# Set of engines held to program order during the attention and gated-projection section

A Trainium2 kernel in Tile, reviewed for correctness before it was run.

## The reference

~~~python
import numpy as np
import jax
import jax.numpy as jnp
def _softmax(x, axis=-1):
    return jax.nn.softmax(x, axis=axis)
def _gelu(x):
    return jax.nn.gelu(x, approximate=True)
def _silu(x):
    return jax.nn.silu(x)
def _sigmoid(x):
    return jax.nn.sigmoid(x)
def _layernorm(x, axis=-1, eps=1e-05):
    m = jnp.mean(x, axis=axis, keepdims=True)
    v = jnp.var(x, axis=axis, keepdims=True)
    return (x - m) / jnp.sqrt(v + eps)
def _scatter_add(tgt, idx, src, axis=0):
    return tgt.at[idx].add(src)
def _segment_sum(src, seg, n):
    return jax.ops.segment_sum(src, seg, n)
kernel_name = 'mk_prb_d1_jaxref_r8_c0c512'
def setup_inputs(seed: int=0):
    np.random.seed(seed)
    _w = jnp.asarray
    def _L0_attn_setup():
        import jax, jax.numpy as jnp
        import numpy as np
        BATCH, SEQ, HIDDEN = (2, 512, 512)
        HEADS, HEAD_DIM, BLOCK = (32, 128, 32)
        LAYER_IDX, N_LAYERS = (1, 32)
        EPS = 1e-05
        def _decays():
            base = 1.0 / 2.0 ** (8.0 / HEADS)
            exponent = jnp.arange(HEADS, dtype=jnp.float32) + 1.0
            factor = 1.0 - LAYER_IDX / (N_LAYERS - 1 + 1e-05) + 1e-05
            slope = (base ** exponent * factor)[:, None, None]
            r = jnp.arange(BLOCK, dtype=jnp.float32) + 1.0
            q_decay = jnp.exp(-slope * r[:, None])
            k_decay = jnp.exp(-slope * (BLOCK - r)[:, None])
            diff = r[:, None] - r[None, :]
            diag = slope[None] * diff[None, None]
            diag = jnp.where(diag >= 0, -diag, -jnp.inf)
            diag_decay = jnp.exp(diag)
            block_decay = jnp.exp(-slope * BLOCK)
            return (q_decay, k_decay, diag_decay, block_decay)
        key = jax.random.key(seed)
        ks = jax.random.split(key, 5)
        s = 0.02
        return {'hidden_states': jax.random.normal(ks[0], (BATCH, SEQ, HIDDEN), jnp.float32), 'qkv_w': jax.random.normal(ks[1], (3 * HEADS * HEAD_DIM, HIDDEN), jnp.float32) * s, 'out_w': jax.random.normal(ks[2], (HIDDEN, HEADS * HEAD_DIM), jnp.float32) * s, 'gate_w': jax.random.normal(ks[3], (HEADS * HEAD_DIM, HIDDEN), jnp.float32) * s, 'norm_w': jnp.ones((HEADS * HEAD_DIM,), jnp.float32)}
    _L0_attn_in = _L0_attn_setup()
    def _L0_ffn_setup():
        import jax, jax.numpy as jnp
        import numpy as np
        R = 16
        NUM_EXPERTS = 8
        TOP_K = 2
        LORA_ALPHA = 32
        SCALING = LORA_ALPHA / R
        key = jax.random.key(seed)
        ks = jax.random.split(key, 6)
        d_in, d_out = (512, 512)
        x = jax.random.normal(ks[0], (4, 256, d_in), dtype=jnp.float32)
        W_base = jax.random.normal(ks[1], (d_out, d_in), dtype=jnp.float32) * 0.02
        b_base = jax.random.normal(ks[2], (d_out,), dtype=jnp.float32) * 0.02
        W_router = jax.random.normal(ks[3], (NUM_EXPERTS, d_in), dtype=jnp.float32) * 0.01
        A = jax.random.normal(ks[4], (NUM_EXPERTS, R, d_in), dtype=jnp.float32) * 0.02
        B = jax.random.normal(ks[5], (NUM_EXPERTS, d_out, R), dtype=jnp.float32) * 0.02
        return {'x': x, 'W_base': W_base, 'b_base': b_base, 'W_router': W_router, 'A': A, 'B': B}
    _L0_ffn_in = _L0_ffn_setup()
    _d = {'L0_attn_hidden_states': _L0_attn_in['hidden_states'], 'L0_attn_qkv_w': _L0_attn_in['qkv_w'], 'L0_attn_out_w': _L0_attn_in['out_w'], 'L0_attn_gate_w': _L0_attn_in['gate_w'], 'L0_attn_norm_w': _L0_attn_in['norm_w'], 'L0_ffn_W_base': _L0_ffn_in['W_base'], 'L0_ffn_b_base': _L0_ffn_in['b_base'], 'L0_ffn_W_router': _L0_ffn_in['W_router'], 'L0_ffn_A': _L0_ffn_in['A'], 'L0_ffn_B': _L0_ffn_in['B']}
    _x0 = _d['L0_attn_hidden_states']
    _d['L0_attn_hidden_states'] = jax.random.normal(jax.random.fold_in(jax.random.key(seed), 1), (2, 512, 512), dtype=_x0.dtype)
    del _x0
    return _d
def reference(L0_attn_hidden_states, L0_attn_qkv_w, L0_attn_out_w, L0_attn_gate_w, L0_attn_norm_w, L0_ffn_W_base, L0_ffn_b_base, L0_ffn_W_router, L0_ffn_A, L0_ffn_B):
    def _L0_attn_ref(hidden_states, qkv_w, out_w, gate_w, norm_w):
        import jax, jax.numpy as jnp
        import numpy as np
        BATCH, SEQ, HIDDEN = (2, 512, 512)
        HEADS, HEAD_DIM, BLOCK = (32, 128, 32)
        LAYER_IDX, N_LAYERS = (1, 32)
        EPS = 1e-05
        def _decays():
            base = 1.0 / 2.0 ** (8.0 / HEADS)
            exponent = jnp.arange(HEADS, dtype=jnp.float32) + 1.0
            factor = 1.0 - LAYER_IDX / (N_LAYERS - 1 + 1e-05) + 1e-05
            slope = (base ** exponent * factor)[:, None, None]
            r = jnp.arange(BLOCK, dtype=jnp.float32) + 1.0
            q_decay = jnp.exp(-slope * r[:, None])
            k_decay = jnp.exp(-slope * (BLOCK - r)[:, None])
            diff = r[:, None] - r[None, :]
            diag = slope[None] * diff[None, None]
            diag = jnp.where(diag >= 0, -diag, -jnp.inf)
            diag_decay = jnp.exp(diag)
            block_decay = jnp.exp(-slope * BLOCK)
            return (q_decay, k_decay, diag_decay, block_decay)
        b, s, _ = hidden_states.shape
        h, d, bs = (HEADS, HEAD_DIM, BLOCK)
        nb = s // bs
        q_decay, k_decay, diag_decay, block_decay = _decays()
        qkv = jax.nn.silu(hidden_states @ qkv_w.T)
        qkv = qkv.reshape(b, s, h, 3, d)
        q = jnp.moveaxis(qkv[:, :, :, 0], 2, 1)
        k = jnp.moveaxis(qkv[:, :, :, 1], 2, 1)
        v = jnp.moveaxis(qkv[:, :, :, 2], 2, 1)
        def to_blocks(x):
            return jnp.moveaxis(x.reshape(b, h, nb, bs, d), 2, 0)
        qb, kb, vb = (to_blocks(q), to_blocks(k), to_blocks(v))
        def step(kv, blk):
            cq, ck, cv = blk
            scores = jnp.einsum('bhnd,bhmd->bhnm', cq, ck) * diag_decay
            intra = jnp.einsum('bhnm,bhmd->bhnd', scores, cv)
            inter = jnp.einsum('bhnd,bhde->bhne', cq * q_decay, kv)
            kv_next = kv * block_decay + jnp.einsum('bhnd,bhne->bhde', ck * k_decay, cv)
            return (kv_next, intra + inter)
        kv0 = jnp.zeros((b, h, d, d), hidden_states.dtype)
        _, out_blocks = jax.lax.scan(step, kv0, (qb, kb, vb))
        attn = jnp.moveaxis(out_blocks, 0, 2)
        attn = attn.reshape(b, h, s, d).transpose(0, 2, 1, 3).reshape(b, s, h * d)
        xf = attn.astype(jnp.float32)
        xf = xf * jax.lax.rsqrt(jnp.mean(xf * xf, axis=-1, keepdims=True) + EPS)
        normed = norm_w * xf.astype(attn.dtype)
        gate = jax.nn.sigmoid(hidden_states @ gate_w.T)
        return gate * normed @ out_w.T
    def _L0_ffn_ref(x, W_base, b_base, W_router, A, B):
        import jax, jax.numpy as jnp
        import numpy as np
        R = 16
        NUM_EXPERTS = 8
        TOP_K = 2
        LORA_ALPHA = 32
        SCALING = LORA_ALPHA / R
        orig_shape = x.shape
        d_in = x.shape[-1]
        x_flat = x.reshape(-1, d_in)
        logits = x_flat @ W_router.T
        probs = jax.nn.softmax(logits, axis=-1)
        topk_probs, topk_idx = jax.lax.top_k(probs, TOP_K)
        topk_probs = topk_probs / jnp.sum(topk_probs, axis=-1, keepdims=True)
        onehot = jax.nn.one_hot(topk_idx, NUM_EXPERTS, dtype=x.dtype)
        combine = jnp.einsum('nk,nke->ne', topk_probs, onehot)
        h = jnp.einsum('nd,erd->ner', x_flat, A)
        hw = h * combine[:, :, None]
        expert_out = jnp.einsum('ner,eor->no', hw, B) * SCALING
        base_out = x_flat @ W_base.T + b_base
        out = base_out + expert_out
        return out.reshape(*orig_shape[:-1], W_base.shape[0])
    x = L0_attn_hidden_states
    xn = _layernorm(x, axis=-1)
    x = x + _L0_attn_ref(xn, L0_attn_qkv_w, L0_attn_out_w, L0_attn_gate_w, L0_attn_norm_w) + _L0_ffn_ref(xn, L0_ffn_W_base, L0_ffn_b_base, L0_ffn_W_router, L0_ffn_A, L0_ffn_B)
    return x
_drawn_inputs = setup_inputs
def setup_inputs(seed=0):
    import zlib
    import numpy as np
    out = dict(_drawn_inputs(seed))
    spreads = {'L0_attn_norm_w': (1.0, 0.2)}
    factors = {'L0_ffn_b_base': 3.786}
    for name, (base, spread) in spreads.items():
        noise = np.random.default_rng([zlib.crc32(name.encode()), seed]).standard_normal(out[name].shape)
        drawn = base * np.exp(spread * noise) if base else spread * noise
        out[name] = jnp.asarray(drawn.astype(out[name].dtype))
    for name, factor in factors.items():
        out[name] = (out[name] * factor).astype(out[name].dtype)
    return out
~~~

## The kernel before

This version passed the check below.

~~~python
from collections import defaultdict
from contextlib import ExitStack
import numpy as np
import concourse.bass as bass
import concourse.tile as tile
from concourse import mybir
from concourse._compat import with_exitstack
from concourse.masks import make_identity
F32 = mybir.dt.float32
AF = mybir.ActivationFunctionType
ALU = mybir.AluOpType
AX = mybir.AxisListType
PSUM = bass.MemoryType.PSUM
DRAM = bass.MemoryType.DRAM
P = 128
B, S, HID = 2, 512, 512
H, D = 32, 128
KC = HID // P
TB = S // P
NT = B * TB
HG = 4
NG = H // HG
NP = H // 2
NE, R = 8, 16
ER = NE * R
SCALING = 32 / R
EPS = 1e-5
LOWEST = -3.0e38
SLOPE = (1 / 2 ** (8 / H)) ** (np.arange(H) + 1.0) * (1.0 - 1 / (32 - 1 + 1e-5) + 1e-5)
BLOCK_DECAY = [float(x) for x in np.exp(-SLOPE * P).astype(np.float32)]
@with_exitstack
def attn_moe_kernel(ctx: ExitStack, tc: tile.TileContext, x, qk_w, v_w, gate_w, out_w, norm_w,
                    decay, base_w, base_b, router_a_w, lora_b, out):
    nc = tc.nc
    dram = ctx.enter_context(tc.tile_pool(name="dram", bufs=1, space=DRAM))
    keep = ctx.enter_context(tc.tile_pool(name="keep", bufs=1))
    ps = ctx.enter_context(tc.tile_pool(name="ps", bufs=1, space=PSUM))
    attention = ctx.enter_context(ExitStack())
    work = attention.enter_context(tc.tile_pool(name="work", bufs=1))
    projections = ctx.enter_context(ExitStack())
    def right(name):
        return projections.enter_context(tc.tile_pool(name=name, bufs=1, side="right"))
    seeded = [ps.tile([P, 512], F32, tag=f"sd{i}", name=f"sd{i}") for i in range(3)]
    banks = {"fr": 2, "sc": 2, "at": 1}
    def bank(tag):
        return ps.tile([P, 512], F32, tag=tag, name=f"ps_{tag}", bufs=banks[tag])
    RING = {"qk": (2, 5), "v": (1, 5), "gate": (1, 3), "scores": (1, 3), "gT": (1, 2), "sq": (1, 1)}
    def ring(tag, shape=None):
        n, bufs = RING[tag]
        return work.tile(shape or [P, n * 512], F32, tag=tag, name=tag, bufs=bufs)
    def mm(o, lhsT, rhs, start, stop):
        nc.tensor.matmul(o, lhsT, rhs, start=start, stop=stop)
    ssq = [keep.tile([P, S], F32, tag=f"ssq{b}", name=f"ssq{b}") for b in range(B)]
    ident = keep.tile([P, P], F32, tag="ident", name="ident")
    ones = keep.tile([P, 1], F32, tag="ones", name="ones")
    nw = keep.tile([P, H], F32, tag="nw", name="nw")
    g_kept = [dram.tile([P, 2, 2, B, S // 2], F32, tag=f"g_kept{p}", name=f"g_kept{p}") for p in range(NP)]
    v_kept, gate_kept = ([dram.tile([P, 2, HG, B, S], F32, tag=f"{n}_kept{i}", name=f"{n}_kept{i}")
                          for i in range(NG // 2)] for n in ("v", "gate"))
    x_kept, x_base = (dram.tile([P, NT, HID], F32, tag=n, name=n) for n in ("x_kept", "x_base"))
    routed = dram.tile([P, NT, NE + ER], F32, tag="routed", name="routed")
    def inv_sqrt(sp, mean_sq, n, name, scale=None):
        a = sp.tile([P, n], F32, tag=f"{name}a", name=f"{name}a")
        y = sp.tile([P, n], F32, tag=f"{name}y", name=f"{name}y")
        z = sp.tile([P, n], F32, tag=f"{name}z", name=f"{name}z")
        if scale is None:
            nc.vector.tensor_scalar_add(a, mean_sq, EPS)
        else:
            nc.vector.tensor_scalar(a, mean_sq, scale, EPS, ALU.mult, ALU.add)
        nc.scalar.activation(z, a, AF.Sqrt)
        nc.vector.reciprocal(y, z)
        nc.vector.tensor_tensor(z, y, y, ALU.mult)
        nc.vector.tensor_tensor(z, z, a, ALU.mult)
        nc.vector.tensor_scalar(z, z, -0.5, 1.5, ALU.mult, ALU.add)
        nc.vector.tensor_tensor(y, y, z, ALU.mult)
        return y
    xs = right("xs")
    aw = right("aw")
    VG = 2 * (NG // 2)
    NSET = VG + NG
    blocks, sums2, operand = {}, {}, {}
    def kind(n):
        return 2 if n >= VG else n % 2
    def load_block(n, fo, ko):
        t = blocks[n, fo, ko] = aw.tile([P, 2, 2, 256], F32, tag="raw", name="raw", bufs=5)
        ks = slice(2 * ko, 2 * ko + 2)
        for i in range(2):
            if kind(n) == 0:
                nc.sync.dma_start(t[:, i], v_w[n - n % 2 + i][:, ks, fo * 256 : (fo + 1) * 256])
            elif kind(n) == 1:
                h = 4 * (n - n % 2) + 4 * i + 2 * fo
                nc.sync.dma_start(t[:, i], gate_w[h : h + 2, :, ks, :].rearrange("f p k d -> p f (k d)"))
            else:
                nc.sync.dma_start(t[:, :, i, :],
                                  qk_w[4 * (n - VG) + 2 * fo + i][:, :, ks, :].rearrange("p u k d -> p u (k d)"))
    def inner(n, block, fi, ki):
        x_, y_ = (ki, fi) if kind(n) == 0 else (fi, ki)
        return block[:, :, x_, y_ * P : (y_ + 1) * P]
    def encode(n, q):
        def outer(k, a, b, op):
            t = sums2[n, k] = aw.tile([P, 2, 2, 256], F32, tag="s", name="s", bufs=3)
            nc.gpsimd.tensor_tensor(t, a, b, op)
        b = {(i, j): blocks.get((n, i, j)) for i in range(2) for j in range(2)}
        if q == 6:
            outer(1, b[1, 0], b[1, 1], ALU.add)
            yield
            outer(2, sums2[n, 1], b[0, 0], ALU.subtract)
            yield
        elif q == 7:
            outer(3, b[0, 0], b[1, 0], ALU.subtract)
        elif q == 3:
            t = sums2[n, 4] = sums2[n, 2]
            nc.gpsimd.tensor_tensor(t, b[0, 1], t, ALU.subtract)
        for _ in range(1 if q == 6 else 3):
            yield
        block = {1: b[0, 0], 2: b[0, 1], 3: sums2.get((n, 4)), 4: b[1, 1], 5: sums2.get((n, 1)),
                 6: sums2.get((n, 2)), 7: sums2.get((n, 3))}[q]
        a11, a12, a21, a22 = (inner(n, block, i, j) for i in range(2) for j in range(2))
        e = aw.tile([P, 4, 2, P], F32, tag="e", name="e", bufs=3)
        nc.gpsimd.tensor_tensor(e[:, 0], a21, a22, ALU.add)
        yield
        nc.gpsimd.tensor_tensor(e[:, 1], e[:, 0], a11, ALU.subtract)
        yield
        nc.gpsimd.tensor_tensor(e[:, 2], a11, a21, ALU.subtract)
        yield
        nc.gpsimd.tensor_tensor(e[:, 3], a12, e[:, 1], ALU.subtract)
        operand[n, q] = {1: a11, 2: a12, 3: e[:, 3], 4: a22, 5: e[:, 0], 6: e[:, 1], 7: e[:, 2]}
    rounds = []
    for n in range(NSET):
        start = {0: [(0, 1), (1, 1), (0, 6)], 1: [(0, 4), (1, 6)]}.get(n, [(n, 1), (n - 1, 4), (n, 6)])
        rounds += start + [(n, q) for q in (2, 5, 7, 3)]
    rounds.append((NSET - 1, 4))
    xnT = xs.tile([P, KC, S], F32, tag="xnT", name="xnT")
    b22 = xs.tile([P, 2, S], F32, tag="b22", name="b22")
    xsum = [xs.tile([P, 2, S], F32, tag=f"xsum{i}", name=f"xsum{i}") for i in range(4)]
    xt = [xs.tile([P, 4, S // 2], F32, tag=f"xt{q}", name=f"xt{q}") for q in range(1, 8)]
    b11, b21 = xnT[:, 0:2], xnT[:, 2:4]
    b12 = ring("qk", [P, 2, S])
    with tc.tile_pool(name="setup", bufs=1, side="right") as sp:
        x_sb = [sp.tile([P, HID], F32, tag=f"x{t}", name=f"x{t}") for t in range(NT)]
        make_identity(nc, ident)
        nc.gpsimd.memset(ones, 1.0)
        wra = sp.tile([P, KC, NE + ER], F32, tag="wra", name="wra")
        wbase = sp.tile([P, KC, HID], F32, tag="wbase", name="wbase")
        for t in range(NT):
            nc.sync.dma_start(x_sb[t], x[t * P : (t + 1) * P, :])
            if t == 2:
                nc.sync.dma_start(wra, router_a_w)
        load_block(0, 0, 0)
        nc.sync.dma_start(wbase, base_w)
        for fo, ko in ((1, 0), (1, 1), (0, 1)):
            load_block(0, fo, ko)
        load_block(1, 0, 0)
        nc.sync.dma_start(nw, norm_w)
        for i in range(2):
            for _ in encode(*rounds[i]):
                pass
        nc.gpsimd.tensor_scalar(nw, nw, 0.5, None, ALU.mult)
        def tokens(t, c):
            b, tt = divmod(t, TB)
            of = slice(tt * P, (tt + 1) * P)
            return xnT[:, c, of] if b == 0 else b12[:, c, of] if c < 2 else b22[:, c - 2, of]
        ra_sb = sp.tile([P, NT, NE + ER], F32, tag="ra_sb", name="ra_sb")
        stats = sp.tile([P, NT, 6], F32, tag="stats", name="stats")
        mv = sp.tile([P, NT, 2], F32, tag="mv", name="mv")
        for g, ts in enumerate(((0,), (1, 2), (3, 4, 5), (6, 7))):
            for t in ts:
                nc.vector.bn_stats(stats[:, t, :], x_sb[t])
                nc.vector.bn_aggr(mv[:, t, :], stats[:, t, :])
            rstd = inv_sqrt(sp, mv[:, ts[0] : ts[-1] + 1, 1], len(ts), f"ln{g}")
            for i, t in enumerate(ts):
                b, tt = divmod(t, TB)
                of = slice(tt * P, (tt + 1) * P)
                xn = ring("gate")
                nc.vector.tensor_scalar(xn, x_sb[t], mv[:, t, 0:1], rstd[:, i : i + 1],
                                        ALU.subtract, ALU.mult)
                tp = bank("fr")
                for c in range(KC):
                    nc.tensor.transpose(tp[:, c * P : (c + 1) * P], xn[:, c * P : (c + 1) * P], ident)
                tp = tp.rearrange("p (c s) -> p c s", c=KC)
                if b == 0:
                    nc.scalar.copy(xnT[:, :, of], tp)
                else:
                    nc.scalar.copy(b12[:, :, of], tp[:, 0:2])
                    nc.scalar.copy(b22[:, :, of], tp[:, 2:4])
                ra = bank("sc")
                for c in range(KC):
                    mm(ra[:, : NE + ER], tokens(t, c), wra[:, c, :], c == 0, c == KC - 1)
                nc.scalar.copy(ra_sb[:, t, :], ra[:, : NE + ER])
        nc.sync.dma_start(routed, ra_sb)
        nc.vector.tensor_tensor(xsum[0], b12, b11, ALU.subtract)
        nc.vector.tensor_tensor(xsum[1], b22, xsum[0], ALU.subtract)
        nc.vector.tensor_tensor(xsum[2], b22, b12, ALU.subtract)
        nc.vector.tensor_tensor(xsum[3], b21, xsum[1], ALU.subtract)
        xo = dict(zip(range(1, 8), (b11, b21, b22, xsum[3], xsum[0], xsum[1], xsum[2])))
        HB = S // 2
        for q in (1, 6, 2, 5, 7, 3, 4):
            i11, i12, i21, i22 = (xo[q][:, c, j * HB : (j + 1) * HB] for c in range(2) for j in range(2))
            t = xt[q - 1]
            nc.vector.tensor_tensor(t[:, 0], i12, i11, ALU.subtract)
            nc.vector.tensor_tensor(t[:, 1], i22, t[:, 0], ALU.subtract)
            nc.vector.tensor_tensor(t[:, 2], i22, i12, ALU.subtract)
            nc.vector.tensor_tensor(t[:, 3], i21, t[:, 1], ALU.subtract)
        for t in range(NT):
            bp = seeded[t % 3]
            for c in range(KC):
                mm(bp, tokens(t, c), wbase[:, c, :], c == 0, c == KC - 1)
            o = ring("scores")
            nc.scalar.copy(o, bp)
            nc.sync.dma_start(x_base[:, t, :], o)
    aw2 = right("aw2")
    state_of = {}
    outer_sums = {}
    def temp(tag):
        return aw2.tile([P, 512], F32, tag=tag, name=tag, bufs=1 if tag.endswith("2") else 2)
    def inner_product(o, r, i, first):
        n, q = rounds[r]
        a = operand[n, q][i]
        x_ = {1: xo[q][:, 0, :HB], 2: xo[q][:, 1, :HB], 3: xo[q][:, 1, HB:], 4: xt[q - 1][:, 3],
              5: xt[q - 1][:, 0], 6: xt[q - 1][:, 1], 7: xt[q - 1][:, 2]}[i]
        for u in range(2):
            if kind(n) == 0:
                nc.tensor.matmul(o.rearrange("p (g j d) -> p j g d", g=2, j=2)[:, u], x_[:, u * P : (u + 1) * P],
                                 a, start=first and u == 0, stop=True, skip_group_check=True)
            else:
                nc.tensor.matmul(o[:, u * HB : (u + 1) * HB], a[:, u], x_, start=first and u == 0, stop=True,
                                 skip_group_check=True)
    ADDED = {1: [(None, "x1")], 6: [("x1", "u2")], 5: [("u2", "u4")], 7: [("u2", "u3"), ("u4", (1, 1))],
             2: [("x1", (0, 0))], 3: [("u4", (0, 1))], 4: [("u3", (1, 0))]}
    qk = {}
    def place(n, fo, to, ij):
        fi, ti = divmod(ij, 2)
        if kind(n) < 2:
            return ring("v")
        item = 4 * (n - VG) + 2 * fo + fi, to
        if item not in qk:
            qk[item] = ring("qk", [P, 2, S])
        return qk[item][:, :, ti * HB : (ti + 1) * HB]
    def result(n, fo, to, ij, v):
        fi, ti = divmod(ij, 2)
        if kind(n) == 1:
            nc.scalar.activation(v, v, AF.Tanh, scale=0.5)
        else:
            nc.scalar.activation(v, v, AF.Silu)
        if kind(n) < 2:
            kept = (v_kept, gate_kept)[kind(n)][n // 2]
            nc.sync.dma_start(kept[:, :, 2 * fo + fi, to, ti * HB : (ti + 1) * HB],
                              v.rearrange("p (u y) -> p u y", u=2))
        elif ij in (1, 2):
            complete((4 * (n - VG) + 2 * fo + fi, to))
    def after(r, i):
        n, q = rounds[r]
        st = state_of[r]
        adds = ADDED[q]
        def put(ij, v, more):
            for (_, to), t in zip(adds, more):
                new = isinstance(to, str)
                o = outer_sums[n, to][ij] if new else place(n, *to, ij)
                def halves(t):
                    return t.rearrange("p (u y) -> p u y", u=2) if len(o.shape) == 3 else t
                if t is None:
                    nc.scalar.copy(o, v)
                else:
                    nc.vector.tensor_tensor(o, halves(v), halves(t), ALU.add)
                if not new:
                    result(n, *to, ij, o)
        def addends(ij):
            return [outer_sums[n, src][ij] if src else None for src, _ in adds]
        def taken(tag, v, ij):
            got = []
            for j, t in enumerate(addends(ij)):
                o = temp(tag + "2" * j)
                if t is None:
                    nc.scalar.copy(o, v)
                else:
                    nc.vector.tensor_tensor(o, v, t, ALU.add)
                got.append(o)
            return got
        if i == 1:
            st["pb"] = seeded[0]
            nc.scalar.copy(st["pb"], st["pa"])
        elif i == 5:
            if len(adds) == 1:
                st["y"] = taken("y", st["pc"], 3)
            else:
                st["y"] = temp("y")
                nc.scalar.copy(st["y"], st["pc"])
        elif i == 2:
            put(0, st["pa"], addends(0))
        elif i == 6:
            st["pd"] = seeded[1 + r % 2]
            nc.scalar.copy(st["pd"], st["pb"])
            st["w"] = taken("w", st["pb"], 1)
        elif i == 3:
            put(1, st["pc"], st["w"])
        elif i == 7:
            if len(adds) == 1:
                put(3, st["pd"], st["y"])
            else:
                c = temp("w2")
                nc.vector.tensor_tensor(c, st["pd"], st["y"], ALU.add)
                put(3, c, addends(3))
        elif i == 4:
            put(2, st["pd"], addends(2))
    moe = {}
    def route():
        f = work.tile([P, 4, NT, NE], F32, tag="squares", name="squares", bufs=2)
        g = work.tile([P, 8, NT], F32, tag="kd", name="kd", bufs=2)
        lg, prio, hit1, hit2 = (f[:, i] for i in range(4))
        c1, m2, c2, w1, w2 = (g[:, i] for i in range(5))
        hl = moe["hl"] = ring("qk", [P, NT, NE, R])
        nc.sync.dma_start(lg, routed[:, :, :NE])
        nc.sync.dma_start(hl, routed[:, :, NE:].rearrange("p t (e r) -> p t e r", e=NE))
        for e in range(NE):
            nc.gpsimd.memset(prio[:, :, e : e + 1], float(NE - e))
        def wide(v):
            return v.unsqueeze(2).to_broadcast([P, NT, NE])
        def largest(m, c, hit):
            nc.vector.tensor_reduce(m, lg, AX.X, ALU.max)
            nc.vector.tensor_tensor(hit, lg, wide(m), ALU.is_equal)
            nc.vector.tensor_tensor(hit, hit, prio, ALU.mult)
            nc.vector.tensor_reduce(c, hit, AX.X, ALU.max)
            nc.vector.tensor_tensor(hit, hit, wide(c), ALU.is_equal)
        m1 = temp("w")[:, :NT]
        largest(m1, c1, hit1)
        nc.vector.scalar_tensor_tensor(lg, hit1, LOWEST, lg, ALU.mult, ALU.add)
        largest(m2, c2, hit2)
        nc.vector.tensor_tensor(w2, m1, m2, ALU.subtract)
        nc.scalar.activation(w2, w2, AF.Tanh, scale=0.5)
        nc.vector.tensor_scalar(w1, w2, SCALING / 2, SCALING / 2, ALU.mult, ALU.add)
        nc.vector.tensor_scalar(w2, w2, -SCALING / 2, SCALING / 2, ALU.mult, ALU.add)
        nc.vector.tensor_tensor(hit1, hit1, wide(w1), ALU.mult)
        nc.vector.tensor_tensor(hit2, hit2, wide(w2), ALU.mult)
        nc.vector.tensor_tensor(hit1, hit1, hit2, ALU.add)
        hl = hl.rearrange("p t e r -> p (t e) r")
        nc.vector.tensor_tensor(hl, hl, hit1.rearrange("p t e -> p (t e)").unsqueeze(2).to_broadcast([P, NT * NE, R]),
                                ALU.mult)
    def transpose_experts():
        hT = moe["hT"] = ring("qk", [P, NT, P])
        moe["wlb"], moe["bias"] = ring("scores"), ring("scores")
        nc.sync.dma_start(moe["wlb"], lora_b)
        nc.sync.dma_start(moe["bias"], base_b.partition_broadcast(P))
        for q in range(2):
            tp = bank("at")
            for i in range(4):
                nc.tensor.transpose(tp[:, i * P : (i + 1) * P],
                                    moe["hl"][:, q * 4 + i].rearrange("p e r -> p (e r)"), ident)
            nc.scalar.copy(hT[:, 4 * q : 4 * q + 4, :], tp.rearrange("p (t n) -> p t n", t=4))
    def experts(t):
        o, x_ = ring("gate"), ring("gate")
        nc.sync.dma_start(o, x_base[:, t, :])
        nc.sync.dma_start(x_, x[t * P : (t + 1) * P, :])
        nc.gpsimd.tensor_tensor(o, o, moe["bias"], ALU.add)
        nc.gpsimd.tensor_tensor(o, o, x_, ALU.add)
        lp = bank("at")
        mm(lp, moe["hT"][:, t, :], moe["wlb"], True, True)
        nc.vector.tensor_tensor(o, o, lp, ALU.add)
        nc.sync.dma_start(x_kept[:, t, :], o)
    later = defaultdict(list)
    ready = {}
    items = []
    now = [0]
    seen = set()
    def complete(item):
        items.append(item)
        g = running[len(items) - 1] = attend(*item)
        ready[len(items) - 1] = now[0] + 4
        for slots in (2, 3, 6):
            later[now[0] + slots].append(g)
    def attend(head, b):
        s_, u, f = head // 8, head // HG % 2, head % HG
        q, k = qk[head, b][:, 0], qk.pop((head, b))[:, 1]
        squares = work.tile([P, 4, TB - 1, 32], F32, tag="squares", name="squares", bufs=2)
        nc.vector.transpose(squares.rearrange("p c j d -> p j c d"), k[:, : (TB - 1) * P])
        yield
        kept = dram.tile([P, 4, TB - 1, 32], F32, tag="k_kept", name="k_kept", bufs=3)
        nc.sync.dma_start(kept, squares)
        mask = work.tile([P, 2, P], F32, tag="mask", name="mask", bufs=3)
        nc.sync.dma_start(mask[:, 0, :], decay[head][:, :P])
        nc.sync.dma_start(mask[:, 1, :], decay[head][P - 1, P : 2 * P].partition_broadcast(P))
        yield
        kt = work.tile([P, 4, TB - 1, 32], F32, tag="kt", name="kt", bufs=2)
        for c in range(4):
            nc.sync.dma_start(kt[32 * c : 32 * c + 32], kept[:, c].rearrange("(a i) j d -> i a j d", a=4))
        v = ring("v")
        nc.sync.dma_start(v, v_kept[s_][:, u, f, b, :])
        yield
        pc = bank("sc")
        for j in range(TB):
            mm(pc[:, j * P : (j + 1) * P], k[:, j * P : (j + 1) * P], q[:, j * P : (j + 1) * P], True, True)
        sc = ring("scores", [P, TB, P])
        nc.vector.tensor_tensor(sc, pc.rearrange("p (j n) -> p j n", j=TB),
                                mask[:, 0, :].unsqueeze(1).to_broadcast([P, TB, P]), ALU.mult)
        qd = work.tile([P, TB - 1, P], F32, tag="qd", name="qd", bufs=3)
        nc.gpsimd.tensor_tensor(qd, q[:, P:].rearrange("p (j n) -> p j n", j=TB - 1),
                                mask[:, 1, :].unsqueeze(1).to_broadcast([P, TB - 1, P]), ALU.mult)
        gate = ring("gate")
        nc.sync.dma_start(gate, gate_kept[s_][:, u, f, b, :])
        yield
        kd = work.tile([P, TB - 1, P], F32, tag="kd", name="kd", bufs=2)
        nc.scalar.activation(kd.rearrange("p j (a d) -> p a j d", a=4), kt, AF.Copy,
                             scale=mask[:, 0, P - 1 : P])
        yield
        pu = bank("sc")
        for j in range(TB - 1):
            mm(pu[:, j * P : (j + 1) * P], kd[:, j, :], v[:, j * P : (j + 1) * P], True, True)
        state = work.tile([P, TB - 1, D], F32, tag="state", name="state", bufs=2)
        nc.vector.tensor_copy(state[:, 0, :], pu[:, :P])
        for j in range(1, TB - 1):
            nc.vector.scalar_tensor_tensor(state[:, j, :], state[:, j - 1, :], BLOCK_DECAY[head],
                                           pu[:, j * P : (j + 1) * P], ALU.mult, ALU.add)
        yield
        pa = bank("at")
        for j in range(TB):
            o = pa[:, j * P : (j + 1) * P]
            mm(o, v[:, j * P : (j + 1) * P], sc[:, j, :], True, j == 0)
            if j:
                mm(o, state[:, j - 1, :], qd[:, j - 1, :], False, True)
        if b not in seen:
            seen.add(b)
            nc.scalar.activation(ssq[b], pa, AF.Square)
        else:
            sq = ring("sq")
            nc.scalar.activation(sq, pa, AF.Square)
            nc.gpsimd.tensor_tensor(ssq[b], ssq[b], sq, ALU.add)
        gT = ring("gT")
        nc.vector.scalar_tensor_tensor(gT, gate, 1.0, pa, ALU.add, ALU.mult)
        yield
        nc.sync.dma_start(g_kept[head // 2][:, :, head % 2, b, :], gT.rearrange("p (f s) -> p f s", f=2))
        yield
    running = {}
    ITEMS = H * B
    def stages():
        for i in range(ITEMS + 2):
            if i < ITEMS:
                while i not in ready or ready[i] > now[0]:
                    yield None
                next(running[i])
            if 1 <= i <= ITEMS:
                next(running[i - 1])
            if i < ITEMS:
                yield True
            if 1 <= i <= ITEMS:
                next(running[i - 1])
                yield True
            if i >= 2:
                next(running[i - 2])
                later[now[0] + 2].append(running[i - 2])
                yield True
    stage = stages()
    SLOTS = ((0, 1), (0, 5), (0, 2), (1, 7), (0, 6), (0, 3), (1, 4))
    credit = 0.0
    in_order = ctx.enter_context(ExitStack())
    for k in range(7 * len(rounds) + 7):
        now[0] = k
        r0, m = divmod(k, 7)
        if m == 0:
            if r0 < len(rounds) and rounds[r0] == (VG, 1):
                in_order.enter_context(tc.manual_schedule(engines={getattr(mybir.EngineType, e) for e in (
                    "PE", "Activation", "DVE", "Pool")}))
            if r0 == 2:
                route()
            if r0 == 5:
                transpose_experts()
            if r0 in range(8, 8 + 3 * NT, 3):
                experts((r0 - 8) // 3)
            if r0 + 2 < len(rounds):
                coming = encode(*rounds[r0 + 2])
            if r0 < len(rounds):
                n, q = rounds[r0]
                state_of[r0] = {}
                for _, to in ADDED[q]:
                    if to == "u3":
                        outer_sums[n, to] = outer_sums[n, "u2"]
                    elif isinstance(to, str):
                        if (n, q) == (1, 1):
                            t = [ring("qk", [P, 2, 512]) for _ in range(2)]
                            outer_sums[n, to] = [t[ij // 2][:, ij % 2] for ij in range(4)]
                        else:
                            t = aw2.tile([P, 4, 512], F32, tag="sum", name="sum", bufs=3)
                            outer_sums[n, to] = [t[:, ij] for ij in range(4)]
                if n + 1 < NSET:
                    for fo, ko in {5: ((0, 0),), 7: ((1, 0), (1, 1)), 3: ((0, 1),)}.get(q, ()):
                        if (n + 1, fo, ko) not in blocks:
                            load_block(n + 1, fo, ko)
        for g in later.pop(k, ()):
            next(g)
        back, i = SLOTS[m]
        r = r0 - back
        if 0 <= r < len(rounds):
            st = state_of[r]
            if i in (1, 5):
                st["pa" if i == 1 else "pc"] = bank("fr" if kind(rounds[r][0]) == 2 or i == 1 else "sc")
            inner_product(st[{1: "pa", 2: "pa", 5: "pc", 3: "pc", 6: "pb", 7: "pd", 4: "pd"}[i]], r, i, i in (1, 5))
            after(r, i)
        if r0 + 2 < len(rounds):
            next(coming, None)
        if items:
            credit = min(credit + 24 / 49, 1.5)
            if credit >= 1 and next(stage):
                credit -= 1
    projections.close()
    HT, HO = S // 2, HID // 2
    gated_pool = right("gated_pool")
    w_o, gated, gsum, wsum = {}, {}, {}, {}
    FIRST, LAST = (1, 6, 5, 7), (2, 3, 4)
    def load_out_w(p):
        g, h = divmod(2 * p, HG)
        w = gated_pool.tile([P, 2, HID], F32, tag=f"wo{p}", name="wo")
        nc.sync.dma_start(w, out_w[g][:, h : h + 2, :])
        for j in range(2):
            nc.scalar.activation(w[:, j, :], w[:, j, :], AF.Copy, scale=nw[:, 2 * p + j : 2 * p + j + 1])
        w_o[p] = w
    def load_gated(f, p):
        gated[f, p] = gated_pool.tile([P, 2, B, HT], F32, tag="gated", name="gated", bufs=4)
        nc.sync.dma_start(gated[f, p], g_kept[p][:, f])
    def operands(f, p):
        a = gated[f, p]
        s = gsum[f, p] = gated_pool.tile([P, 4, HT], F32, tag="gsum", name="gsum", bufs=3)
        nc.vector.tensor_tensor(s[:, 0], a[:, 0, 1], a[:, 1, 1], ALU.add)
        nc.vector.tensor_tensor(s[:, 1], s[:, 0], a[:, 0, 0], ALU.subtract)
        nc.vector.tensor_tensor(s[:, 2], a[:, 0, 0], a[:, 0, 1], ALU.subtract)
        nc.vector.tensor_tensor(s[:, 3], a[:, 1, 0], s[:, 1], ALU.subtract)
        w = w_o[p]
        b11, b12, b21, b22 = w[:, 0, :HO], w[:, 0, HO:], w[:, 1, :HO], w[:, 1, HO:]
        t = wsum[f, p] = gated_pool.tile([P, 4, HO], F32, tag="wsum", name="wsum", bufs=3)
        nc.gpsimd.tensor_tensor(t[:, 0], b12, b11, ALU.subtract)
        nc.gpsimd.tensor_tensor(t[:, 1], b22, t[:, 0], ALU.subtract)
        nc.gpsimd.tensor_tensor(t[:, 2], b22, b12, ALU.subtract)
        nc.gpsimd.tensor_tensor(t[:, 3], b21, t[:, 1], ALU.subtract)
    def out_product(f, p, n, sums):
        a, s, w, t = gated[f, p], gsum[f, p], w_o[p], wsum[f, p]
        l, r = {1: (a[:, 0, 0], w[:, 0, :HO]), 2: (a[:, 1, 0], w[:, 1, :HO]), 3: (s[:, 3], w[:, 1, HO:]),
                4: (a[:, 1, 1], t[:, 3]), 5: (s[:, 0], t[:, 0]), 6: (s[:, 1], t[:, 1]),
                7: (s[:, 2], t[:, 2])}[n]
        for i in range(2):
            nc.tensor.matmul(sums[n][:, i * HO : (i + 1) * HO], l[:, i * P : (i + 1) * P], r,
                             start=p == 0 and i == 0, stop=p == NP - 1, skip_group_check=True)
    EARLY = 3
    sums = [{}, {}]
    early = iter([(i, n) for i in range(EARLY) for n in FIRST])
    def pass_on():
        for k in sorted(later):
            for g in later.pop(k):
                next(g)
    pass_on()
    now[0] += 4
    for i in range(EARLY):
        load_gated(0, i)
        load_out_w(i)
    load_out_w(EARLY)
    left = 0
    for s_ in stage:
        left += 1
        if left == 5:
            sums[0].update({1: bank("fr"), 6: bank("fr"), 5: seeded[0], 7: seeded[1]})
        if 5 <= left < 5 + EARLY:
            operands(0, left - 5)
        if left >= 7:
            for e in [next(early, None), next(early, None)]:
                if e:
                    out_product(0, *e, sums[0])
        if left > 1:
            pass_on()
    pass_on()
    for e in early:
        out_product(0, *e, sums[0])
    in_order.close()
    attention.close()
    late = ctx.enter_context(tc.tile_pool(name="late", bufs=1))
    pr = bank("at")
    sums[0][2], sums[0][3], sums[0][4] = bank("sc"), bank("sc"), seeded[2]
    load_gated(0, EARLY)
    load_out_w(EARLY + 1)
    for i in range(EARLY):
        for n in LAST:
            out_product(0, i, n, sums[0])
        if i == 0:
            rms = []
            for b in range(B):
                for tt in range(TB):
                    mm(pr[:, b * TB + tt : b * TB + tt + 1], ssq[b][:, tt * P : (tt + 1) * P], ones, True, True)
            rms = inv_sqrt(late, pr[:, : B * TB], B * TB, "rms", 1.0 / (H * D))
    x_back = late.tile([P, NT, HID], F32, tag="x_back", name="x_back")
    todo = [(0, p) for p in range(EARLY, NP)] + [(1, p) for p in range(NP)]
    HELD = 3
    def finish(f, n, b, half, u, v):
        y = late.tile([P, 2, HO], F32, tag=f"y{n}", name=f"y{n}")
        for i in range(2):
            t = b * TB + 2 * f + i
            nc.vector.scalar_tensor_tensor(y[:, i], u[:, i * HO : (i + 1) * HO], rms[:, t : t + 1],
                                           x_back[:, t, half * HO : (half + 1) * HO], ALU.mult, ALU.add)
        for i in range(2):
            t = b * TB + 2 * f + i
            nc.vector.scalar_tensor_tensor(y[:, i], v[:, i * HO : (i + 1) * HO], rms[:, t : t + 1],
                                           y[:, i], ALU.mult, ALU.add)
            nc.sync.dma_start(out[t * P : (t + 1) * P, half * HO : (half + 1) * HO], y[:, i])
    def whole(n):
        return late.tile([P, 2 * HO], F32, tag=n, name=n)
    def first_results(f):
        m = sums[f]
        p1, p5, u2, u3, u4 = (whole(n) for n in ("p1", "p5", "u2", "u3", "u4"))
        nc.scalar.copy(p1, m[1])
        nc.vector.tensor_tensor(u2, m[6], p1, ALU.add)
        nc.scalar.copy(p5, m[5])
        nc.vector.tensor_tensor(u3, m[7], u2, ALU.add)
        nc.vector.tensor_tensor(u4, u2, p5, ALU.add)
        return p1, p5, u3, u4
    for i, (f, p) in enumerate(todo):
        if i + 1 < len(todo):
            load_gated(*todo[i + 1])
        if f == 0:
            if p + 2 < NP:
                load_out_w(p + 2)
            if p == NP // 2:
                nc.sync.dma_start(x_back, x_kept)
        if (f, p) == (1, 0):
            sums[1][1] = bank("at")
            sums[1][6], sums[1][5], sums[1][7], sums[1][4] = bank("fr"), bank("fr"), seeded[0], seeded[1]
            sums[1][2], sums[1][3] = bank("sc"), bank("sc")
        operands(f, p)
        for n in FIRST + (LAST if f == 0 or p < NP - HELD else ()):
            out_product(f, p, n, sums[f])
        if (f, p) == (0, NP - 1):
            p1, p5, u3, u4 = first_results(0)
            finish(0, 1, 0, 0, p1, sums[0][2])
            finish(0, 2, 0, 1, u4, sums[0][3])
            finish(0, 3, 1, 0, u3, sums[0][4])
            finish(0, 4, 1, 1, u3, p5)
    for n in LAST:
        for p in range(NP - HELD, NP):
            out_product(1, p, n, sums[1])
        if n == 2:
            p1, p5, u3, u4 = first_results(1)
            finish(1, 4, 1, 1, u3, p5)
            finish(1, 1, 0, 0, p1, sums[1][2])
        else:
            finish(1, n, *((0, 1, u4) if n == 3 else (1, 0, u3)), sums[1][n])
def _decay():
    base = 1.0 / 2.0 ** (8.0 / H)
    slope = base ** (np.arange(H) + 1.0) * (1.0 - 1 / (32 - 1 + 1e-5) + 1e-5)
    dist = np.arange(S)[None, :] - np.arange(P)[:, None]
    table = np.where(dist >= 0, np.exp(-slope[:, None, None] * np.maximum(dist, 0)), 0.0)
    return table.astype(np.float32)
def _chunked(w):
    return w.reshape(w.shape[0], KC, P).transpose(2, 1, 0)
def kernel(**inputs):
    import concourse.bacc as bacc
    from concourse.bass_utils import run_bass_kernel_spmd
    a = {n.removeprefix("L0_"): np.asarray(v) for n, v in inputs.items()}
    qkv = a["attn_qkv_w"].reshape(H, 3, D, KC, P)
    router_a = np.concatenate([a["ffn_W_router"], a["ffn_A"].reshape(ER, HID)], axis=0)
    laid = {
        "x": a["attn_hidden_states"].reshape(B * S, HID),
        "qk_w": qkv[:, :2].transpose(0, 4, 1, 3, 2),
        "v_w": qkv[:, 2].reshape(NG, HG, D, KC, P).transpose(0, 4, 3, 1, 2).reshape(NG, P, KC, HG * D),
        "gate_w": a["attn_gate_w"].reshape(H, D, KC, P).transpose(0, 3, 2, 1),
        "out_w": a["attn_out_w"].reshape(HID, NG, HG, D).transpose(1, 3, 2, 0),
        "norm_w": a["attn_norm_w"].reshape(H, D).transpose(1, 0),
        "decay": _decay(),
        "base_w": _chunked(a["ffn_W_base"]),
        "base_b": a["ffn_b_base"],
        "router_a_w": _chunked(router_a),
        "lora_b": a["ffn_B"].transpose(0, 2, 1).reshape(ER, HID),
    }
    nc = bacc.Bacc("TRN2", target_bir_lowering=False, num_devices=1)
    arrays, args = {}, []
    for name, v in laid.items():
        v = np.ascontiguousarray(v)
        arrays[f"in_{name}"] = v
        args.append(nc.dram_tensor(f"in_{name}", v.shape, mybir.dt.from_np(v.dtype), kind="ExternalInput").ap())
    args.append(nc.dram_tensor("out_0", (B * S, HID), F32, kind="ExternalOutput").ap())
    with tile.TileContext(nc) as tc:
        attn_moe_kernel(tc, *args)
    r = run_bass_kernel_spmd(nc, [arrays], core_ids=[0])
    return r.results[0]["out_0"].reshape(B, S, HID)
~~~

## The change

From the first query/key round until the tail of attention, the kernel fixes the issue order of chosen engines to the order in which the code is written. This version puts the SP queue under that order, so that weight, mask, value, gate and spill transfers go out exactly where the slot loop places them. ScalarE is handed back to the automatic scheduler, which can fill its gaps with whichever copies, activations and weight scalings are ready. The arithmetic, tiles and pools stay as they were.

~~~diff
--- before.py
+++ after.py
@@ -456,9 +456,9 @@
         r0, m = divmod(k, 7)
         if m == 0:
             if r0 < len(rounds) and rounds[r0] == (VG, 1):
                 in_order.enter_context(tc.manual_schedule(engines={getattr(mybir.EngineType, e) for e in (
-                    "PE", "Activation", "DVE", "Pool")}))
+                    "PE","DVE", "Pool", "SP")}))
             if r0 == 2:
                 route()
             if r0 == 5:
                 transpose_experts()
~~~

## The check

The check is the build for the chip, then a run in the instruction-level simulator with its race detector on. The run must end, and the outputs must be finite and agree with the reference within bounds. The ways it can end:

A. it passes
B. a data race: two accesses to the same memory (SBUF, PSUM or DRAM) that nothing orders, a PSUM bank conflict among them
C. a semaphore race: a wait that different increments can meet, or an increment or clear that is not ordered with a wait and can change what the wait sees
D. deadlock or hang: instructions wait on each other for ever, whether the build finds the cycle, the simulator stops, or the run times out
E. NaN or inf turns up in an output or on the way
F. wrong values: finite, but they differ from the reference by more than the check allows
G. a read of memory that was never written or still holds another tile's data, or an access out of bounds
H. the build refuses the kernel: no space, an operand or instruction that the hardware rules do not allow, or a check of the builder such as low-precision accumulation
I. the chip stops the program with an error

## The review, before the run

Only issue order changes. Semaphores are still derived from tile accesses, and shapes, dtypes and sums are untouched. Races and wrong values are therefore unlikely. The real risk is a cycle: an SP transfer that waits for a slot whose last reader needs a later SP transfer. The test is whether, at the first write of each tile in program order, the last reader of some tile that holds a slot of its tag has already come.

**`raw`, bufs=5.** Set n+1 loads at rounds (n,5), (n,7) and (n,3). Blocks (0,0) and (1,0) of set n are last read by the q=7 encode, which runs during round (n,2). Block (0,1) is finished at the end of (n,5). Block (1,1) is finished in (n+1,6), before the load at (n+1,5). All of these point backwards.

**Attention timing.** Round (8,1) is index 55, so the section starts at slot 385. The first eight items complete at slots 411, 419, 425, 432, 433, 440, 446 and 454, and the pattern repeats every 49 slots. With `credit + 24 / 49`, the first stage call of items 3 to 10 falls at 436, 442, 448, 454, 460, 466, 472 and 478, and that of item 11 at 485, so it is periodic too; it runs the fourth step (A) where the `kt` step has already run. The `kd` call (B) for item i comes with the first stage call of item i+1.

- `mask`, bufs=3: item 6 writes at 449 and item 3 is last read at 442. Safe.
- `kt`, bufs=2: item 4 writes at 439 and item 2 is read at 436; item 5 writes at 446 and item 3 is read at 442. Safe.
- `gate`, bufs=3: the reader D of item i is two slots or more before A of item i+3. Safe.
- `v` (5), `squares` (2) and `gT` (2) are all read before reuse.

**The end of the loop deserves the least trust.** With no set 16, the last items complete at 775, 776, 782, 783 and 790.

- `kt` of item 62 is written at 789, but `kt` of item 60 is read by `kd` only at the first step of `for s_ in stage`. SP stops there.
- In the first `pass_on()`, `mask` of item 63 also waits for `kd` of item 60, and `kt` of item 63 waits for `kd` of item 61.
- The transfers of `load_gated` and `load_out_w` stand behind these on SP.

With ScalarE also in program order this would close a cycle. `kd` of item 61 would stand behind `nc.scalar.activation(w[:, j, :], ...)`, which needs `wo`, and `wo` is behind `kt` of item 63 on SP.

ScalarE is now free, so `kd` of items 60 and 61 needs only four things:
- `kt` 60 and 61, written at 782 and 788;
- masks 60 and 61, written at 779 and 785;
- two `kd` slots, released by the state matmuls of items 58 and 59 at 781 and 787;
- none of the transfers behind the stalled one.

All stand earlier than the stalled transfers, so both activations run and SP moves on. In the tail, gates 61, 62 and 63 need D of 58, 59 and 60, which come before them. Item 63 has spare `v` slots.

**ScalarE out of order.** Its first writes are `kd`, `ssq`, `sq`, `sum` and the `y`/`w` temporaries. Tiles of one tag keep code order, and their earlier readers precede them in the code. `sum` with bufs=3 works out: `x1` of n+1 takes `x1` of n, `u2` takes `u4`, and `u4` takes the old `u2`. ScalarE already ran unpinned through rounds 0–54.

**PSUM.** Copies into `seeded` are followed by `start=False` matmuls. Those banks keep the written-bits set by the base projection, and the Trainium skill's PSUM page says ScalarE writes do not change them. Data dependencies order copy and matmul. `fr` (2), `sc` (2) and `at` (1) are allocated in the same PE order as before.

**Pool reuse.** `gated_pool` lies over memory freed by `projections.close()`, whose readers are all earlier in the code. `late` opens after `attention.close()`.

**Residual doubt.** `manual_schedule` might treat a DMA queue differently from a compute engine, or might refuse the forward slot wait at slot 789.

Chances: A 0.76, B 0.02, C 0.01, D 0.15, E 0.005, F 0.015, G 0.01, H 0.025, I 0.005.
Forecast: A

## The result

The version passed the check.

## An earlier try

An earlier version of this change deadlocked:

~~~text
DeadlockException: Deadlock detected!
Tile qd_8139 (needed by I-8140, InstTensorTensor from kernel.py::395) is waiting for a slot of tag 'qd' (without tag= or offset=, a tile's tag is its name) of pool 'work' (bufs=3); all of that tag's slots are held by qd_7937, qd_7999, qd_8104.
Tile kt_8030 (needed by I-8031, InstDMACopy from kernel.py::384) is waiting for a slot of tag 'kt' (without tag= or offset=, a tile's tag is its name) of pool 'work' (bufs=2); all of that tag's slots are held by kt_7954, kt_8023.
If the tiles on a line above must be live at the same time, raise bufs= for their tag or give some of them another tag.
  line 673, in kernel: with tile.TileContext(nc) as tc:
~~~

From that version to this one:

~~~diff
--- before.py
+++ after.py
@@ -457,7 +457,7 @@
         if m == 0:
             if r0 < len(rounds) and rounds[r0] == (VG, 1):
                 in_order.enter_context(tc.manual_schedule(engines={getattr(mybir.EngineType, e) for e in (
-                    "PE", "Activation", "DVE", "SP")}))
+                    "PE","DVE", "Pool", "SP")}))
             if r0 == 2:
                 route()
             if r0 == 5:
~~~

## Why

**The risky place is the end of the slot loop, where SP meets a wait that points forward in the code.** The earlier try's deadlock report locates it.

Tiles and instructions share one number counter in the report: tile `kt_8030` is needed by I-8031. One `kt` step issues a `kt` tile, four transfers, a `v` tile and one transfer, which is seven numbers. 8023 + 7 = 8030, so the two tiles belong to adjacent steps with nothing between them. That fits items 61 and 62, at slots 788 and 789. At 788 the only matching product entry is `(0, 6)`, and no round is left for it. By the two-slot ring, `kt_7954` is then item 60.

Counting on from `qd_8104` through B of item 60, C of 60, D of 59, the `g_kept` transfer and the start of A of item 62 lands exactly on 8139. So `qd_8104` is item 61 and `qd_8139` is item 62.

**The cycle of the earlier try, in code order:**
1. `kt` of item 62 on SP waits for the slot of `kt` of item 60.
2. Then come the `load_out_w` calls: the transfers `nc.sync.dma_start(w, out_w[g][:, h : h + 2, :])` on SP and the scalings `nc.scalar.activation(w[:, j, :], ...)` on ScalarE.
3. Last, in the first step of `for s_ in stage`, `kd` of item 60 reads `kt` of item 60 on ScalarE.

The waiter (1) needs the holder's reader (3). With ScalarE in program order, (3) stands behind the scalings in (2). Those need the `wo` transfers, which SP holds behind (1).

The `qd` line of the report follows from this. D of item 59, which releases a `qd` slot, stands on the in-order PE behind C of item 60, which needs the missing `kd`.

**Why this version holds.** The forward wait of `kt` 62 is still there. ScalarE is no longer in the set, so `kd` 60 may issue before the weight scalings. Its inputs all come earlier:
- `mask` 60 is loaded at slot 779 and `kt` 60 at 782.
- Its `kd` slot is released by C of item 58 at 781.

Likewise `kd` 61 needs `mask` 61 at 785, `kt` 61 at 788 and C of item 59 at 787. `mask` 63 and `kt` 63, written in the first `pass_on()`, therefore get their slots too.

**Other places.** Apart from the wait of `kt` 62 at slot 789, the SP rings look backwards inside the loop. Inside the loop, `raw` (5), `mask` (3) and `gate` (3) each find their earlier reader before the new write in code order. Pool is in the set now, and `qd` of item 62 waits for D of item 59, which comes before it in the code. PSUM is untouched: PE keeps its order, and data dependencies order the copies into `seeded` before the matmuls that add to them.

**What the slip would be.** Adding "Activation" to this set would restore the cycle by the count above. All five engines together is not run.

**What the runs decide.** The version before, with ScalarE, PE, DVE and Pool in order and SP free, passed. With SP in and Pool out it deadlocked. With ScalarE out and Pool back it passed. The last step changed two engines at once, so the runs alone do not separate them; the code does, since no step of the cycle runs on Pool. The set PE, DVE and SP with Pool free is not run.

Whether the new order is faster is not shown.

## On a chip

The pass says nothing of speed on a chip: whether in-order SP transfers stall behind the forward slot wait for long enough to matter is not measured, and nothing shown settles it. The copies into `seeded` followed by adding matmuls also rely on written-bits left by earlier matmuls, which the Trainium skill's PSUM page reports as measured on trn2. No chip run of this kernel is shown.

## The review in hindsight

The forecast was right. The deciding step was the tail count: "`kt` of item 62 is written at 789, but `kt` of item 60 is read by `kd` only at the first step of `for s_ in stage`. SP stops there." It then listed what `kd` of items 60 and 61 needs, and found it all earlier than the stalled transfers. The earlier try's report names this very `kt` slot.

One point can be added. For ScalarE in program order it wrote "`kd` of item 61 would stand behind" the scalings, with `wo` behind `kt` of item 63. That is a real cycle, but one already closes an item sooner. `load_out_w` is called before `for s_ in stage`, so `kd` of item 60 already stands behind the scalings, and `kt` of item 62 already stands in front of `wo`. The conclusion is unaffected.

The 0.15 left on deadlock was for doubts about the scheduler's handling of SP and of the forward wait; the pass closes them for this kernel.

## What to carry to other kernels

When engines are pinned to program order, list every slot wait whose releasing reader comes later in the code than the waiting write. Such a wait is safe only if the releasing engine can reach that reader without needing anything queued behind the waiter. Pinning a DMA queue together with the engine that consumes both the stalled ring and later loads can close a cycle that neither pin closes alone. Look first at prologues and epilogues, where a loop's regular spacing of write and reader breaks.
